# A change to a kernel

A Trainium2 kernel in raw Bass. Each change is traced through the code before it is run; then its result is given, and at the end why.

## The inputs

From the reference program:

~~~python
kernel_name = 'mk_gnn_preln_d2_gnn_r16_206b36'
~~~

The reference program's inputs, by name, type and shape:

~~~text
x: float32 [6250, 128]
src: int32 [200000]
dst: int32 [200000]
edge_attr_16: float32 [200000, 16]
L0_gnn_W1l: float32 [256, 128]
L0_gnn_W1r: float32 [256, 128]
L0_gnn_b1: float32 [256]
L0_gnn_W2l: float32 [128, 256]
L0_gnn_W2r: float32 [128, 256]
L0_gnn_b2: float32 [128]
L0_gnn_gamma: float32 [128]
L0_gnn_beta: float32 [128]
L1_gnn_W: float32 [128, 128]
L1_gnn_W_edge: float32 [16, 128]
L1_gnn_att_src: float32 [4, 32]
L1_gnn_att_dst: float32 [4, 32]
L1_gnn_att_edge: float32 [4, 32]
L1_gnn_bias: float32 [128]
~~~

## The kernel

This version passes the check below. Parts that the changes do not touch are left out, as marked.

~~~python
import itertools
from contextlib import ExitStack
import concourse.bass as bass
import numpy as np
from concourse import mybir
from concourse.alu_op_type import AluOpType as ALU
F32 = mybir.dt.float32
I32 = mybir.dt.int32
BF16 = mybir.dt.bfloat16
I16 = mybir.dt.int16
ACT = mybir.ActivationFunctionType
AX = mybir.AxisListType
DVE_ONLY = (mybir.EngineType.DVE,)
P = 128
N_NODES, D = 6250, 128
N_EDGES, D_EDGE = 200000, 16
D_HID = 256
HEADS, C_HEAD = 4, 32
N_BLK = -(-N_NODES // P)
QUAD = 4
NB = -(-N_BLK // QUAD) * QUAD
TAIL = N_NODES - (N_BLK - 1) * P
J = 15
TRI = 3
NT = J // TRI
MAX_CHUNKS = (N_EDGES + N_BLK * (P - 1)) // P
N_GRP = 2 * -(-MAX_CHUNKS // (2 * J))
KC = -(-N_GRP * J // P)
NK = KC * P
assert NK >= (N_GRP + 1) * J
E_PAD = KC * P * P
# ... lines 32 to 35 left out
BIG = float(2.0 ** 100)
EPS = 1e-5
SLOPE = 0.2
# ... lines 39 to 44 stand in the diff
NG = N_BLK // 7
NPR = -(-N_BLK // 2)
UN_S, UNITS = 16, P // 16
NV = N_BLK * P
NO_ROW = 128.0
assert 2 * N_BLK <= NO_ROW and NO_ROW + 2 * N_BLK <= 256
# ... lines 51 to 53 left out
class Chain:
# ... lines 55 to 63 left out
    def link(self, ins, alone=False):
        self.mark(ins)
        if alone:
            hold(self.eng, self.semaphore, self.count())
        else:
            self.join()
    def end(self):
        assert self.i is None or self.n == self.per, (self.n, self.per)
# ... lines 72 to 81 left out
def build(nc, x, src, dst, edge_attr, W1l, W1r, b1, W2l, W2r, b2, gamma, beta,
          W, W_edge, att_src, att_dst, att_edge, bias, out):
    with ExitStack() as top:
        stages = []
        used, stale, kinds = [], [], {}
        def sb(name, shape, dt=F32, at=top):
            return at.enter_context(nc.sbuf_tensor(f"{name}_{len(stages)}", shape, dt))
        def ps(name, shape, at):
            return at.enter_context(nc.psum_tensor(f"{name}_{len(stages)}", shape, F32))
        def sem(name, at, gathers=False):
            for n in itertools.count():
                h = at.enter_context(nc.semaphore(f"{name}_{len(stages)}" + n * "_"))
                assert h.num not in stale
                if kinds.setdefault(h.num, gathers) == gathers:
                    used.append(h.num)
                    return h
        src_pad = nc.dram_tensor("src_pad", [E_PAD], I32).ap()
        dst_pad = nc.dram_tensor("dst_pad", [E_PAD], I32).ap()
        ae_tab = nc.dram_tensor("ae_tab", [N_EDGES * HEADS + 4 * P * HEADS], F32).ap()
# ... lines 101 to 103 left out
        a_tab = nc.dram_tensor("a_tab", [NSL, P, N_BLK * P], BF16).ap()
# ... lines 105 to 118 left out
        ek4i = sb("ek4i", [P, KC], I32)
        ident = sb("ident", [P, P])
        rowi = sb("rowi", [P, P])
        coli = sb("coli", [P, 1])
        ones = sb("ones", [P, P])
# ... lines 124 to 136 left out
        ACC = sb("ACC", [P, NB, MW])
        AE = sb("AE", [P, HEADS, NK])
        XS = ExitStack()
# ... lines 140 to 145 stand in the diff
        DFREE = sb("DFREE", [P, NOV, P], I16, XS)
        DCOL = sb("DCOL", [P, NOV], F32, XS)
        START = sb("START", [P, N_BLK + 1], F32, XS)
        flat_a = AE[:].rearrange("p h k -> p (h k)")
        flat_c = ACC[:].rearrange("p b f -> p (b f)")
        def stage(body):
            stages.append(body.__name__)
            with ExitStack() as at, nc.Block() as block:
                if stale:
                    @block.sync
                    def _(sp):
                        low = 0
                        while low < len(stale):
                            high = low
                            while high + 1 < len(stale) and stale[high + 1] == stale[high] + 1:
                                high += 1
                            sp.sem_clear(range(stale[low], stale[high] + 1))
                            low = high + 1
# ... lines 164 to 166 left out
        def front(at, block):
# ... lines 168 to 171 left out
            s_we = sem("l_we", at)
            s_w = sem("l_w", at)
            s_x = sem("l_x", at)
# ... lines 175 to 180 stand in the diff
            s_px = sem("l_px", at)
            s_t1 = sem("l_t1", at)
            s_b = [sem(f"l_b{k}", at, gathers=True) for k in range(NG)]
# ... lines 184 to 199 left out
            s_es = [sem(f"e_es{u}", at) for u in range(3)]
            s_ea = sem("e_a", at)
            s_ec = sem("e_c", at)
            s_em = sem("e_m", at)
# ... lines 204 to 207 left out
            X = flat_c[:, 0:NB * D].rearrange("p (b f) -> p b f", b=NB)
            zr = flat_c[:, NB * D:NB * D + 4 * P]
            BROW = flat_a[:, 0:NV].bitcast(I32).rearrange("p (b e) -> p b e", e=P)
            ae_o = flat_a[:, NV:NV + 3 * P].rearrange("p (u e) -> p u e", u=3)
            pieces = SPL[:].rearrange("p b s f -> p (b s f)")
            OHA = pieces[:, 0:KC * P].rearrange("p (c n) -> p c n", c=KC)
            OHB_ = pieces[:, KC * P:KC * (P + N_BLK)].rearrange("p (c n) -> p c n", c=KC)
# ... lines 215 to 225 left out
            first_i = sb("first_i", [P, KC], I32, at)
            key_i = sb("key_i", [P, 2, KC], I32, at)
            key_b = sb("key_b", [P, 2, KC], BF16, at)
# ... lines 229 to 262 left out
            atd = sb("atd", [P, D], F32, at)
            ate = sb("ate", [P, D], F32, at)
# ... lines 265 to 270 stand in the diff
            at_t = sb("at_t", [P, 2, 4, P], F32, at)
            psx = ps("psx", [P, 512], at)
# ... lines 273 to 275 left out
            attr = edge_attr.rearrange("(p e) d -> p (e d)", p=EP)
            aeo = ae_tab[0:N_EDGES * HEADS].rearrange("(p e) -> p e", p=EP)
            n_tail = E_PAD - N_EDGES
            tail_cols = 112
# ... lines 280 to 286 stand in the diff
                    sp.dma_start(first_i[:, 0:KC - 1], dst[0:(KC - 1) * P * P].rearrange("(c p e) -> p c e", p=P, e=P)[:, :, 0]
                                 ).then_inc(s_fd, 16)
                    sp.wait_ge(s_z, 1)
                    sp.dma_start(first_i[0:rows_last, KC - 1:], dst[(KC - 1) * P * P:].rearrange("(r e) -> r e", e=P // 2)[::2, 0:1]
                                 ).then_inc(s_fd, 16)
                sp.dma_start(dst_pad[0:N_EDGES].rearrange("(a b) -> a b", a=400),
                             dst.rearrange("(a b) -> a b", a=400)).then_inc(s_dp, 16)
                sp.dma_start(X[:, 0:full // 2, :], xb[:, 0:full // 2, :]).then_inc(s_x, 16)
                sp.wait_ge(s_z, 2)
                sp.dma_start(X[0:TAIL, full, :], x[full * P:, :]).then_inc(s_x, 16)
# ... lines 297 to 303 stand in the diff
                                 ).then_inc(s_at[t % 4], 16)
                    if t == 6:
                        sp.dma_start(src_pad[0:N_EDGES].rearrange("(a b) -> a b", a=400),
                                     src.rearrange("(a b) -> a b", a=400)).then_inc(s_zt, 16)
                        sp.dma_start(src_pad[N_EDGES:].rearrange("(a b) -> a b", b=tail_cols),
                                     zr[0:tail_rows, 0:tail_cols].bitcast(I32)).then_inc(s_zt, 16)
                    if t == 7:
# ... lines 311 to 313 left out
                        sp.dma_start(ae_tab[N_EDGES * HEADS:].rearrange("(a b) -> a b", a=16),
                                     zr[0:16, 0:P]).then_inc(s_zt, 16)
                    r = t - 3
                    if r >= 0:
# ... lines 318 to 329 stand in the diff
                pool.iota(irow[:], pattern=[[1, P]], base=0, channel_multiplier=0).then_inc(s_id, 1)
                pool.iota(icol[:], pattern=[[0, 1]], base=0, channel_multiplier=1).then_inc(s_id, 1)
# ... lines 332 to 343 left out
            def _(act):
# ... lines 345 to 347 left out
                act.dma_start(ate[:], row.to_broadcast([P, D])).then_inc(s_we, 16)
                act.dma_start(X[:, full // 2:full, :], xb[:, full // 2:, :]).then_inc(s_x, 16)
# ... lines 350 to 354 left out
                for t, a in ((ats, att_src), (atd, att_dst)):
                    row = a.rearrange("h c -> (h c)").rearrange("(o f) -> o f", o=1)
                    act.dma_start(t[:], row.to_broadcast([P, D])).then_inc(s_w, 16)
                for t, a in ((gam, gamma), (bet, beta), (bia, bias)):
                    act.dma_start(t[:], a.rearrange("(o f) -> o f", o=1).to_broadcast([P, D])).then_inc(s_w, 16)
                with nc.allow_non_contiguous_dma(reason="256 words"):
# ... lines 361 to 367 stand in the diff
                        act.copy(at_t[:, t % 2, :, 0:EP], pet[:, t % 2, :, 0:EP]).then_inc(s_ec, 1)
                    if t >= 1:
                        r = t - 1
                        act.wait_ge(s_em, r + 1)
                        if r >= 3:
                            act.wait_ge(s_es[r % 3], 16 * (r // 3))
# ... lines 374 to 380 stand in the diff
                    act.wait_ge(s_rs, k + 1)
                    q = slice(7 * k, 7 * k + 7)
                    act.copy(SPL[:, q, 1], X[:, q]).then_inc(s_h2, 1)
# ... lines 384 to 387 left out
                for b in range(N_BLK, NB):
                    act.activation(H[:, b, 0:D], X[:, b], ACT.Relu, bias=sh[:, b:b + 1], scale=rs[:, b:b + 1])
                for k in range(NG):
                    q = slice(7 * k, 7 * k + 7)
                    for b in range(7 * k, 7 * k + 7):
                        last = act.activation(H[:, b, 0:D], X[:, b], ACT.Relu, bias=sh[:, b:b + 1], scale=rs[:, b:b + 1])
# ... lines 394 to 399 left out
                second(NG - 1)
                more(99)
# ... lines 402 to 408 stand in the diff
                        for n in range(4):
                            mm = pe.transpose(pet[:, t % 2, n, 0:EP], at_in[0:EP, t % 4, n * P:n * P + P],
                                              ident[0:EP, 0:EP])
                        mm.then_inc(s_ea, 1)
                    if t >= 1:
                        r = t - 1
                        pe.wait_ge(s_ec, r + 1)
                        if r == 0:
                            pe.wait_ge(s_bd, 1)
                        if r >= 2:
                            pe.wait_ge(s_eo, r - 1)
                        for n in range(4):
                            mm = pe.matmul(pem[0:EP, r % 2, n * 32:n * 32 + 32], at_t[:, r % 2, n, 0:EP],
                                           BD[:].rearrange("p e h -> p (e h)"), start=True, stop=True)
                        mm.then_inc(s_em, 1)
# ... lines 424 to 430 stand in the diff
                for c in range(KC):
# ... lines 432 to 437 stand in the diff
                pe.wait_ge(s_w, 16 * 11)
                for m in range(2):
                    pe.transpose(psw[:, 0, m * P:m * P + P], wl[:, m, :], ident[:])
                    pe.transpose(psw[:, 0, (2 + m) * P:(3 + m) * P], wr[:, m, :], ident[:])
                    pe.transpose(psw[:, 1, 2 * m * P:(2 * m + 1) * P], w2l[:, m * P:m * P + P], ident[:])
                    mm = pe.transpose(psw[:, 1, (2 * m + 1) * P:(2 * m + 2) * P], w2r[:, m * P:m * P + P], ident[:])
                mm.then_inc(s_wt, 1)
                more(AHEAD - 6)
                pe.wait_ge(s_st, 1)
                pe.matmul(psx[:, 192:192 + N_BLK], S1[:], START[:, 0:N_BLK], start=True, stop=False)
                pe.matmul(psx[:, 192:192 + N_BLK], S2[:], START[:, 1:N_BLK + 1], start=False, stop=True).then_inc(s_nx, 1)
                more(1)
                pe.wait_ge(s_nc, 1)
                pe.matmul(psx[:, 0:N_BLK], EV[:], START[:, 0:N_BLK], start=True, stop=True)
                pe.matmul(psx[:, 64:64 + N_BLK], EV[:], NXT[:], start=True, stop=True)
                pe.matmul(psx[:, 128:128 + N_BLK], OD[:], NXT[:], start=True, stop=True).then_inc(s_pr, 1)
                more(1)
                pe.wait_ge(s_nch, 1)
                pe.matmul(psx[:, 256:256 + N_BLK], lt[:], nch[:], start=True, stop=True)
                pe.matmul(psx[:, 320:320 + N_BLK], ones[:], nch[:], start=True, stop=True).then_inc(s_tri, 1)
                more(99)
            @block.vector
            def _(dve):
                c = Chain(dve, own)
                dve.memset(first_i[:, KC - 1:], SENTINEL).then_inc(s_z, 1)
                dve.memset(X[:, full:, :], 0.0).then_inc(s_z, 1)
                dve.memset(eps[:], EPS)
                dve.memset(BLK[:], 0)
                dve.memset(START[:, N_BLK:], float(N_EDGES))
                dve.memset(cnt[:], 0.0)
                dve.memset(ones[:], 1.0)
# ... lines 469 to 472 left out
                c.link(dve.tensor_scalar(ident[:], rowi[:], coli[:], None, ALU.is_equal))
# ... lines 474 to 481 left out
                dve.memset(T3[:, 0], float(N_EDGES))
# ... lines 483 to 487 left out
                for n, oh, w in ((0, OHA, P), (1, OHB_, N_BLK)):
                    last = dve.tensor_tensor(oh, iob[:, None, 0:w].to_broadcast([P, KC, w]),
                                             key_b[:, n][:, :, None].to_broadcast([P, KC, w]), ALU.is_equal)
# ... lines 491 to 494 left out
                dve.tensor_copy(pg[:], pgi[:])
                c.link(dve.tensor_reduce(mr[:], wm[:, 2].rearrange("p (h c) -> p h c", h=HEADS), AX.X, ALU.add))
# ... lines 497 to 502 stand in the diff
                c.link(dve.tensor_copy(TOT[:], psx[:, 128:128 + N_BLK]))
                c.link(dve.tensor_tensor_scan(INC[:], ones[:, 0:N_BLK], TOT[:], 0.0, ALU.mult, ALU.add))
                c.link(dve.tensor_tensor(INC[:], INC[:], TOT[:], ALU.subtract))
                c.link(dve.tensor_tensor(t1[:], psx[:, 64:64 + N_BLK], INC[:], ALU.add))
                c.link(dve.tensor_scalar(t1[:], t1[:], -1.0, 0.0, ALU.add, ALU.max))
                dve.tensor_copy(t1i[:], t1[:]).then_inc(s_t1, 1)
# ... lines 509 to 514 stand in the diff
                for b in range(NB):
                    last = dve.bn_stats(st[:, b], X[:, b])
                c.link(last)
                scales(dve, c, st, ms[:], nv[:], rs[:], sh[:], sd[:], s_v, s_a, s_r, 0)
                def residual(k):
                    q = slice(7 * k, 7 * k + 7)
                    dve.wait_ge(s_h1, 2 * k + 2)
                    dve.tensor_tensor(X[:, q], H[:, q, 0:D], SPL[:, q, 0], ALU.subtract).then_inc(s_rs, 1)
                def lowest(k):
                    q = slice(7 * k, 7 * k + 7)
                    dve.wait_ge(s_h2, k + 1)
                    dve.tensor_tensor(SPL[:, q, 2], X[:, q], SPL[:, q, 1], ALU.subtract)
                def in_row(k):
                    q = slice(7 * k, 7 * k + 7)
                    dve.wait_ge(s_b[k], 16 * 7)
                    c.link(dve.tensor_tensor(BC[:], BROW[:, q], dcol[:, q][:, :, None].to_broadcast([P, 7, P]), ALU.is_lt))
                    c.link(dve.tensor_reduce(bc[:, q], BC[:], AX.X, ALU.add))
                    dve.scalar_tensor_tensor(START[:, q], t1[:, q], float(P), bc[:, q], ALU.mult, ALU.add
                                             ).then_inc(s_bc, 1)
                def weights():
# ... lines 535 to 540 left out
                    dve.tensor_reduce(WXh[:, :, C_HEAD], wmh[:, 0], AX.X, ALU.add)
                    dve.tensor_reduce(WX[:, XW:], wmh[:, 1], AX.X, ALU.add)
# ... lines 543 to 555 left out
                dve.sem_inc(s_st, 1)
                NX = psx[:, 192:192 + N_BLK]
# ... lines 558 to 566 left out
                sec, end = psx[:, 64:64 + N_BLK], psx[:, 128:128 + N_BLK]
                c.link(dve.tensor_copy(ps_s[:], psx[:, 0:N_BLK]))
# ... lines 569 to 593 left out
                c.link(dve.tensor_copy(TOT[:], psx[:, 320:320 + N_BLK]))
                c.link(dve.tensor_tensor_scan(INC[:], ones[:, 0:N_BLK], TOT[:], 0.0, ALU.mult, ALU.add))
                c.link(dve.tensor_tensor(INC[:], INC[:], TOT[:], ALU.subtract))
                c.link(dve.tensor_tensor(VAL[:, :, 0], psx[:, 256:256 + N_BLK], INC[:], ALU.add))
# ... lines 598 to 610 left out
        def count_sums(at, block):
# ... lines 612 to 666 left out
            order = list(range(EARLY)) + list(range(N_BLK, NSL)) + list(range(EARLY, N_BLK))
            OV0, T0 = EARLY, 8
            assert EARLY % 2 == 0
# ... lines 670 to 677 left out
            NQ = NB // QUAD
            BEHIND = OV0 + NOV + 8
            behind_at = [max(BEHIND + k, QUAD * k + QUAD + NOV + 2) for k in range(NQ - 2)] + [NSL, NSL]
            fetch_at = [t + 3 for t in behind_at]
            assert T0 + 4 + NOV <= OV0 + 4 and all(behind_at[k] > behind_at[k - 1] for k in range(1, NQ - 1))
            @block.sync
            def _(sp):
# ... lines 685 to 692 left out
                for u in range(2):
                    sp.wait_ge(s_sv[u], 8 * NSL)
            @block.gpsimd
            def _(pool):
# ... lines 697 to 709 left out
                done = 0
# ... lines 711 to 735 left out
            def _(act):
                def turned(f):
# ... lines 738 to 740 left out
                    act.copy(LH[:, f % 2], psT[:, 0:2 * P].rearrange("p (n c) -> p n c", n=2)[:, :, :, None]
                             .to_broadcast([P, 2, P, 2])).then_inc(s_lh, 1)
# ... lines 743 to 755 left out
            def _(pe):
# ... lines 757 to 795 left out
                for i in range(NSL):
                    for u in range(UNITS):
# ... lines 798 to 800 left out
                        if u == 3:
                            if i == T0:
                                pe.wait_ge(s_lm, 1)
                                pe.transpose(psC[0:4, 0:NOV], LM[:], ident[0:NOV, 0:NOV]).then_inc(s_lt, 1)
                            if i == T0 + 1:
                                pe.wait_ge(s_cx, 1)
                                pe.transpose(psC[0:NOV, 0:4], CX[:], ident[0:4, 0:4]).then_inc(s_ct, 1)
# ... lines 808 to 823 left out
            def _(dve):
# ... lines 825 to 857 left out
                def rows(i):
# ... lines 859 to 869 left out
                    dve.tensor_reduce(to, psR[:, i % 2, 0:3 * D].rearrange("p (s f) -> p f s", s=3),
                                      AX.X, ALU.add).then_inc(s_rs, 1)
# ... lines 872 to 920 left out
                for i in range(NSL):
                    for u in range(UNITS):
# ... lines 923 to 925 left out
                        if u == 3:
                            if 0 <= i - 3 - OV0 < NOV:
                                whole(i - 3 - OV0)
                            for k in range(NQ - 2):
# ... lines 930 to 937 left out
                rows(NSL - 2)
                rows(NSL - 1)
                behind(NQ - 2)
                behind(NQ - 1)
        stage(count_sums)
        def hidden(at, block):
# ... lines 944 to 946 left out
            assert (NP2 - 2) % HU == 0
# ... lines 948 to 968 left out
            def _(sp):
                sp.dma_start(b2all[:], b2.rearrange("(o f) -> o f", o=1).to_broadcast([P, D])).then_inc(s_r, 16)
            @block.gpsimd
            def _(pool):
                pool.wait_ge(s_r, 16)
                with pool.Fori(0, NP2) as t:
                    hold(pool, s_s, t + 1)
                    pair = bass.ds(t * PAIR, PAIR)
                    pool.tensor_tensor(H[:, pair, 0:D], H[:, pair, 0:D],
                                       b2all[:, None, :].to_broadcast([P, PAIR, D]), ALU.add).then_inc(s_b, 1)
# ... lines 979 to 1006 left out
            def _(pe):
                def turn(t, u, fresh=False):
# ... lines 1009 to 1012 left out
                    for n in range(PAIR):
                        pe.transpose(pt[:, u, n * P:n * P + P], A2[:, u, n], ident[:])
                        mm = pe.transpose(pt[:, u, (PAIR + n) * P:(PAIR + n + 1) * P], H2[:, u, n], ident[:])
# ... lines 1016 to 1032 left out
                pe.sem_inc(s_p, 1)
                pe.sem_inc(s_h, 1)
                pe.sem_inc(s_o, 2)
# ... lines 1036 to 1048 left out
            def _(dve):
                def mean(t, u):
                    dve.tensor_tensor(A2[:, u], ACC[:, bass.ds(t * PAIR, PAIR), 0:D],
                                      RCNT[:, bass.ds(t * PAIR, PAIR)][:, :, None].to_broadcast([P, PAIR, D]),
# ... lines 1053 to 1067 left out
                dve.sem_inc(s_y, 2)
# ... lines 1069 to 1085 left out
        def product_and_norm(at, block):
            NQ = NB // QUAD
# ... lines 1088 to 1095 left out
            s_gi = sem("g_i", at)
# ... lines 1097 to 1121 left out
            s_p = sem("q_p", at)
            s_x = sem("q_x", at)
            s_ag = [sem(f"q_ag{k}", at, gathers=True) for k in range(2)]
# ... lines 1125 to 1130 stand in the diff
            lt = sb("lt", [N_BLK, N_BLK], F32, at)
            equ = sb("equ", [N_BLK, N_BLK], F32, at)
            scol = sb("scol", [N_BLK, 1], F32, at)
# ... lines 1134 to 1152 left out
            X = sb("X", [P, 3, QUAD, D], F32, at)
# ... lines 1154 to 1156 left out
            sd = sb("sd", [P, QUAD], F32, at)
            rs = sb("rs", [P, 2, QUAD], F32, at)
            sh = sb("sh", [P, 2, QUAD], F32, at)
# ... lines 1160 to 1167 stand in the diff
            pw = ps("pw", [P, 2, 512], at)
            pe_a = ps("pe_a", [P, 512], at)
            full = N_BLK - 1
            xb = x[0:full * P].rearrange("(b p) f -> p b f", p=P)
            tab = x_tab.rearrange("(b p) f -> p b f", p=P)
# ... lines 1173 to 1179 stand in the diff
            def blocks(q):
                return slice(QUAD * q, QUAD * q + width(q))
            @block.sync
            def _(sp):
                for i, t in enumerate(order):
# ... lines 1185 to 1191 left out
                    for n in range(KC):
                        if i == columns[n] + 6:
                            sp.wait_ge(s_gy, n + 1)
                            low = max(n * P - 1, 0)
                            sp.dma_start(KL[:, n % 2, (n == 0):], KEY[P - 1:P, low:n * P + P]).then_inc(s_gl[n % 2], 16)
                    o = i - 4
                    if 0 <= o < NOV:
# ... lines 1199 to 1204 stand in the diff
                    n = 1 if q < NQ - 1 else 1
                    pool.wait_ge(s_xl[q % 3], 16 * (q // 3 + n))
                    pool.tensor_tensor(X[:, q % 3], X[:, q % 3], bet[:, None, :].to_broadcast([P, QUAD, D]), ALU.add
                                       ).then_inc(s_b, 1)
                flat = ae_tab.rearrange("(o e) -> o e", o=1)
                def edge_terms(n):
                    if n >= 2:
                        pool.wait_ge(s_at, n - 1)
                    pool.indirect_dma_start(aer[:, n % 2, :], None, flat, bass.IndirectOffsetOnAxis(
                        ap=ek4i[:, n:n + 1], axis=1)).then_inc(s_ag[n % 2], 16)
                def bias(q):
                    pool.wait_ge(s_h, q + 1)
                    pool.tensor_tensor(X[:, q % 3], X[:, q % 3], bia[:, None, :].to_broadcast([P, QUAD, D]), ALU.add
                                       ).then_inc(s_bi, 1)
                flat_s = src_pad.rearrange("(o e) -> o e", o=1)
                flat_d = dst_pad.rearrange("(o e) -> o e", o=1)
                def chunk_rows(n):
                    pool.wait_ge(s_gi, n + 1)
# ... lines 1223 to 1229 stand in the diff
                pool.wait_ge(s_rt, 16 * NOV)
                for q in range(NQ):
                    if q >= 2:
# ... lines 1233 to 1237 left out
                        beta(q)
                    if q >= 2:
# ... lines 1240 to 1245 stand in the diff
            def _(act):
                def load(q):
                    if q >= 3:
                        act.wait_ge(s_xk[q % 3], 16 * (q // 3))
                    if q < NQ - 1:
                        act.dma_start(X[:, q % 3], xb[:, QUAD * q:QUAD * q + QUAD, :]).then_inc(s_xl[q % 3], 16)
                    else:
                        act.dma_start(X[0:TAIL, q % 3, 0], x[full * P:, :]).then_inc(s_xl[q % 3], 16)
# ... lines 1254 to 1257 left out
                def norm(q):
# ... lines 1259 to 1266 left out
                    for b in range(width(q)):
                        last = act.activation(V[:, b], X[:, q % 3, b], ACT.Relu, bias=sh[:, 1, b:b + 1],
                                              scale=rs[:, 1, b:b + 1])
                    last.then_inc(s_h, 1)
                def keep(q):
                    act.wait_ge(s_bi, q + 1)
                    act.dma_start(x_keep[:, QUAD * q:QUAD * q + QUAD, :], X[:, q % 3]).then_inc(s_xk[q % 3], 16)
# ... lines 1274 to 1277 left out
                def turned(n):
# ... lines 1279 to 1281 left out
                    act.copy(AEP[:, n % 2], pe_a[:]).then_inc(s_ac, 1)
                    act.wait_ge(s_ac, n + 1)
                    act.dma_start(ae_t[:, :, n * P:(n + 1) * P], AEP[:, n % 2].rearrange("p (h k) -> p h k", h=HEADS)
# ... lines 1285 to 1287 left out
                for i in range(NSL):
                    for q in range(NQ - 1):
                        if i == ends[q] + 1:
                            norm(q)
                        if i == ends[q] + 2 and q + 2 < NQ:
# ... lines 1293 to 1297 left out
                    if i in turns:
                        turned(turns.index(i))
                norm(NQ - 1)
                for q in range(NQ):
                    if ends[q] + 4 >= NSL:
                        keep(q)
                    if ends[q] + 5 >= NSL:
                        store(q)
                act.wait_ge(s_xt, 16 * NQ)
                for k in range(3):
                    act.wait_ge(s_xk[k], 16 * ((NQ - k + 2) // 3))
                for k in range(2):
                    act.wait_ge(s_as[k], 16 * ((KC - k + 1) // 2))
            @block.tensor
            def _(pe):
# ... lines 1313 to 1320 left out
                def turn(q):
# ... lines 1322 to 1324 left out
                    for b in range(width(q)):
                        mm = pe.transpose(pt[:, b * P:b * P + P], V[:, b], ident[:])
# ... lines 1327 to 1335 left out
                def turn_edges(n):
# ... lines 1337 to 1339 left out
                    row = aer[:, n % 2, :].rearrange("k (e h) -> k h e", h=HEADS)
                    for h in range(HEADS):
                        mm = pe.transpose(pe_a[:, h * P:h * P + P], row[:, h], ident[:])
                    mm.then_inc(s_at, 1)
                def blocks_of_chunks(n):
                    pe.wait_ge(s_ge, n + 1)
                    pe.matmul(psg[:, 0:2], GE[:], dq[:], start=True, stop=True)
                    pe.matmul(psg[:, P:2 * P], ones[0:N_BLK, :], GE[:], start=True, stop=True).then_inc(s_gk, 1)
                def turn_chunks(n):
                    pe.wait_ge(s_gf, n + 1)
                    for m in range(3):
                        mm = pe.transpose(psg[:, P + m * P:P + m * P + P], rowsf[:, m], ident[:])
                    mm.then_inc(s_gt, 1)
                def chunk_starts(step):
                    if step == 0:
                        pe.matmul(psg[0:N_BLK, 0:1], START[:, 0:N_BLK], ident[:, 0:1], start=True, stop=True)
                        pe.matmul(psg[0:N_BLK, 1:2], START[:, 1:N_BLK + 1], ident[:, 0:1], start=True, stop=True
# ... lines 1357 to 1363 left out
                for i in range(NSL):
# ... lines 1365 to 1367 left out
                    for h in range(N_BLK):
# ... lines 1369 to 1371 left out
                        if h == 30:
                            if i < 3:
                                chunk_starts(i)
                            for n in range(KC):
# ... lines 1376 to 1379 left out
                        if h == 8 and i in turns:
                            turn_edges(turns.index(i))
                        if h == 24 and 1 <= i <= NOV:
                            combine(i - 1)
                        if h == 40:
                            for q in range(NQ):
# ... lines 1386 to 1392 left out
                for q in range(NQ - 2, NQ):
# ... lines 1394 to 1396 left out
            def _(dve):
                c = Chain(dve, own)
                def rows(i):
# ... lines 1400 to 1410 left out
                    dve.tensor_reduce(to, psR[:, i % 2, 0:3 * D].rearrange("p (s f) -> p f s", s=3),
                                      AX.X, ALU.add).then_inc(s_rs, 1)
# ... lines 1413 to 1417 left out
                def normed(q):
# ... lines 1419 to 1433 left out
                    c.link(dve.tensor_tensor(U[:, 0:w], U[:, 0:w], gam[:, None, :].to_broadcast([P, w, D]), ALU.mult))
                    dve.wait_ge(s_b, q + 1)
                    dve.tensor_tensor(X[:, q % 3, 0:w], X[:, q % 3, 0:w], U[:, 0:w], ALU.add).then_inc(s_f, 1)
                    dve.wait_ge(s_f, q + 1)
                    for b in range(w):
                        last = dve.bn_stats(st[:, b], X[:, q % 3, b])
# ... lines 1440 to 1445 left out
                def store(q):
# ... lines 1447 to 1454 left out
                    quad = slice(QUAD * q, QUAD * q + QUAD)
                    dve.tensor_tensor(SELF[:, quad], H[:, quad].rearrange("p b (h c) -> p b h c", h=HEADS)[:, :, :, C_HEAD],
                                      ADST[:, quad], ALU.add)
                def chunk_starts(step):
                    if step == 0:
# ... lines 1460 to 1462 left out
                        dve.tensor_tensor(equ[:], ident[0:N_BLK, 0:N_BLK], equ[:], ALU.subtract)
# ... lines 1464 to 1480 left out
                def columns_of(n):
                    return slice(n * P, n * P + P)
                def chunk_blocks(n):
                    dve.tensor_scalar(GE[:], rowi[0:N_BLK, :], float(n * P), nchc[:], ALU.add, ALU.is_ge).then_inc(s_ge, 1)
                def chunk_edges(n):
                    dve.wait_ge(s_gk, n + 1)
                    c.link(dve.tensor_scalar(ek[:], psg[:, 0:1], tcol[:], float(n * P * P), ALU.add, ALU.add))
                    c.link(dve.tensor_scalar(ek[:], ek[:], float(N_EDGES), None, ALU.min))
                    dve.tensor_copy(eki[:, n % 2, 0:1], ek[:])
                    dve.tensor_scalar(eki[:, n % 2, 1:2], ek[:], 1.0, None, ALU.add)
                    dve.tensor_scalar(ek4i[:, n:n + 1], ek[:], float(HEADS), None, ALU.mult).then_inc(s_gi, 1)
# ... lines 1492 to 1497 left out
                def chunk_keys(n):
# ... lines 1499 to 1504 left out
                    c.link(dve.tensor_scalar(KEY[:, k], KEY[:, k], P - 0.5, None, ALU.min))
                    dve.tensor_copy(REL[:, k], KEY[:, k])
# ... lines 1507 to 1512 stand in the diff
                    low = n * P + (n == 0)
                    dve.tensor_tensor(LINK[:, low:n * P + P], KL[:, n % 2, (n == 0):P], KEY[0:1, low:n * P + P], ALU.subtract)
                    dve.tensor_tensor(WHOLE[:, k], KEY[0:1, k], KL[:, n % 2, 1:], ALU.subtract)
                for i in range(NSL):
                    if i < 4:
                        chunk_starts(i)
                    for n in range(KC):
# ... lines 1520 to 1527 left out
                    for n in range(KC):
                        if i == columns[n]:
                            chunk_blocks(n)
                    if i == columns[-1] + 6:
                        dve.tensor_copy(BLK[:, 2:N_GRP + 2, 0:J],
# ... lines 1533 to 1538 stand in the diff
                        if i == ends[q] + 4:
                            store(q)
                    for q in range(NQ):
# ... lines 1542 to 1544 left out
                turned(NQ - 2)
                normed(NQ - 1)
                store(NQ - 2)
                turned(NQ - 1)
                store(NQ - 1)
        stage(product_and_norm)
        XS.close()
        def attention(at, block):
            R = J * HEADS
            UN = 12
            assert N_GRP % UN == 0
# ... lines 1556 to 1626 left out
            assert J == 15
# ... lines 1628 to 1654 left out
            def _(act):
                def keys(g):
                    act.copy(KB[:], KEY[:, bass.ds(g * J, J)][:, None, :].to_broadcast([P, HEADS, J])
# ... lines 1658 to 1695 left out
            def _(pe):
                def turn_one_hot(g, u, banks):
                    for n in banks:
# ... lines 1699 to 1701 left out
                        for j in range(4 * n, min(4 * n + 4, J)):
                            mm = pe.transpose(pt[:, n % 2, (j % 4) * P:(j % 4 + 1) * P], OH[:, u % 4, j, :], ident[:])
                        if n == NF - 1:
                            hold(pe, s_kb, g + 1)
                            mm = pe.transpose(pk, KB[:].rearrange("p h j -> p (h j)"), ident[:])
# ... lines 1707 to 1724 left out
                pe.sem_inc(s_x, 1)
                for h in range(HEADS):
                    mm = pe.transpose(pt[0:NB, 0, h * P:h * P + P], ADST[:, :, h], ident[:])
# ... lines 1728 to 1739 left out
                def step(i, u, g):
                    hold(pe, s_l, g + 2)
                    pe.transpose(pl, L[:].rearrange("p h j -> p (h j)"), ident[:]).then_inc(s_lt, 1)
# ... lines 1743 to 1759 left out
                    pe.transpose(pc[:, 192:192 + R], CM[:], ident[0:R, 0:R]).then_inc(s_rt, 1)
# ... lines 1761 to 1771 left out
            def _(dve):
# ... lines 1773 to 1805 left out
                for signal, n in ((s_ms, 2), (s_te, 2), (s_mk, 1), (s_l, 1)):
                    dve.sem_inc(signal, n)
# ... lines 1808 to 1824 left out
                for signal, n in ((s_c, 3 * TRI), (s_fx, 1), (s_p, 1), (s_mp, 1)):
                    dve.sem_inc(signal, n)
# ... lines 1827 to 1915 left out
        def finish(at, block):
            NQ = NB // QUAD
# ... lines 1918 to 1924 left out
            s_x = [sem(f"f_x{k}", at) for k in range(NQ)]
            shape = [P, NB, HEADS]
            sl = sb("sl", shape, F32, at)
            mr = sb("mr", shape, F32, at)
# ... lines 1929 to 1933 left out
            X = sb("X", [P, NB, D], F32, at)
# ... lines 1935 to 1998 left out
            def _(sp):
                full = N_BLK - 1
                o = out[0:full * P].rearrange("(b p) f -> p b f", p=P)
                for q in range(NQ):
                    sp.dma_start(X[:, blocks(q), :], x_keep[:, blocks(q), :]).then_inc(s_x[q], 16)
                for q in range(NQ - 1):
                    sp.wait_ge(s_d, q + 1)
                    sp.dma_start(o[:, blocks(q), :], X[:, blocks(q), :]).then_inc(s_t, 16)
                sp.wait_ge(s_d, NQ)
                sp.dma_start(out[full * P:, :], X[0:TAIL, full, :]).then_inc(s_t, 16)
                sp.wait_ge(s_t, 16 * NQ)
# ... lines 2010 to 2026 left out
~~~

## The check

Each version is built for the chip and then run in the instruction-level simulator with its race detector on. The run must end, and the outputs must be finite and agree with the reference within bounds. A version can fail by a data race, a semaphore race, a deadlock, NaN or inf, wrong values, a read of memory that it has not written, or a refusal by the build. The simulator fills memory that was never written with NaN and refuses most reads of bytes that still belong to an earlier tile.

## Change 1, to the kernel above

~~~diff
--- before.py
+++ after.py
@@ -39,6 +39,8 @@
 EP, ES = 125, 32
 E_STEPS = N_EDGES // (EP * ES)
 assert E_STEPS * EP * ES == N_EDGES
+E_FIRST = 26
+E_REST = E_STEPS - E_FIRST
 NOV = -(-(N_EDGES // P) // P)
 NSL = N_BLK + NOV
 assert NSL % 2 == 0 and N_BLK % 7 == 0
@@ -140,6 +142,7 @@
         H = sb("H", [P, NB, XW], F32, XS)
         SPL = sb("SPL", [P, NB, 3, D], BF16, XS)
         lastp = sb("lastp", [P, 1], F32, XS)
+        MB = sb("MB", [P, HEADS, D_EDGE], F32, XS)
         VAL = sb("VAL", [P, N_BLK, 4], F32, XS)
         OVI = sb("OVI", [P, N_BLK], I32, XS)
         OVG_I = sb("OVG_I", [P, N_BLK], I32, XS)
@@ -175,6 +178,7 @@
             s_z = sem("l_z", at)
             s_id = sem("l_id", at)
             s_bd = sem("l_bd", at)
+            s_md = sem("l_md", at)
             s_oh = sem("l_oh", at)
             s_hi = sem("l_hi", at)
             s_hc = sem("l_hc", at)
@@ -265,6 +269,7 @@
             wm = sb("wm", [P, 3, D], F32, at)
             mr = sb("mr", [P, HEADS], F32, at)
             m8 = sb("m8", [P, 8], F32, at)
+            md = sb("md", [D_EDGE, HEADS, D_EDGE], F32, at)
             pg = sb("pg", [P, 1], F32, at)
             pgi = sb("pgi", [P, 1], I32, at)
             at_in = sb("at_in", [P, 4, ES * D_EDGE], F32, at)
@@ -280,7 +285,7 @@
             tail_rows = n_tail // tail_cols
             assert tail_rows * tail_cols == n_tail and tail_rows <= P
             rows_last = -(-N_EDGES // P) - (KC - 1) * P
-            AHEAD = 34
+            AHEAD = 22
             @block.sync
             def _(sp):
                 with nc.allow_non_contiguous_dma(reason="one edge of a row"):
@@ -297,7 +302,7 @@
                 sp.wait_ge(s_io, 3)
                 sp.dma_start(dst_pad[N_EDGES:].rearrange("(a b) -> a b", b=tail_cols),
                              padt[0:tail_rows, 0:tail_cols]).then_inc(s_dp, 16)
-                for t in range(E_STEPS):
+                for t in range(E_FIRST):
                     if t >= 4:
                         sp.wait_ge(s_ea, t - 3)
                     sp.dma_start(at_in[0:EP, t % 4, :], attr[:, t * ES * D_EDGE:(t + 1) * ES * D_EDGE]
@@ -318,12 +323,12 @@
                         sp.wait_ge(s_eo, r + 1)
                         sp.dma_start(aeo[:, r * ES * HEADS:(r + 1) * ES * HEADS], ae_o[0:EP, r % 3, :]
                                      ).then_inc(s_es[r % 3], 16)
-                for r in range(E_STEPS - 3, E_STEPS):
+                for r in range(E_FIRST - 3, E_FIRST):
                     sp.wait_ge(s_eo, r + 1)
                     sp.dma_start(aeo[:, r * ES * HEADS:(r + 1) * ES * HEADS], ae_o[0:EP, r % 3, :]
                                  ).then_inc(s_es[r % 3], 16)
                 for u in range(3):
-                    sp.wait_ge(s_es[u], 16 * ((E_STEPS - u + 2) // 3))
+                    sp.wait_ge(s_es[u], 16 * ((E_FIRST - u + 2) // 3))
                 sp.wait_ge(s_zt, 16 * 5)
             @block.gpsimd
             def _(pool):
@@ -361,7 +366,7 @@
                     act.dma_start(b1c[:], b1.rearrange("(m p) -> p m", p=P)).then_inc(s_w, 16)
                 done = [0]
                 def edges(t):
-                    if t < E_STEPS:
+                    if t < E_FIRST:
                         act.wait_ge(s_ea, t + 1)
                         if t >= 2:
                             act.wait_ge(s_em, t - 1)
@@ -374,7 +379,7 @@
                         act.copy(ae_o[0:EP, r % 3, :], pem[0:EP, r % 2, 0:ES * HEADS]).then_inc(s_eo, 1)
                 def more(n):
                     for _ in range(n):
-                        if done[0] <= E_STEPS:
+                        if done[0] <= E_FIRST:
                             edges(done[0])
                             done[0] += 1
                 def second(k):
@@ -402,7 +407,7 @@
             @block.tensor
             def _(pe):
                 def edges(t):
-                    if t < E_STEPS:
+                    if t < E_FIRST:
                         pe.wait_ge(s_at[t % 4], 16 * (t // 4 + 1))
                         if t >= 2:
                             pe.wait_ge(s_ec, t - 1)
@@ -424,7 +429,7 @@
                 done = [0]
                 def more(n):
                     for _ in range(n):
-                        if done[0] <= E_STEPS:
+                        if done[0] <= E_FIRST:
                             edges(done[0])
                             done[0] += 1
                 pe.wait_ge(s_oh, 1)
@@ -432,6 +437,9 @@
                     mm = pe.matmul(psx[:, 0:N_BLK], OHA[:, c], OHB_[:, c], start=(c == 0), stop=(c == KC - 1))
                 mm.then_inc(s_hi, 1)
                 pe.wait_ge(s_hc, 1)
+                pe.wait_ge(s_md, 1)
+                pe.matmul(psx[:, 384:384 + HEADS * D_EDGE], ones[0:D_EDGE, :], md[:].rearrange("k h d -> k (h d)"),
+                          start=True, stop=True)
                 pe.matmul(psx[:, 64:64 + N_BLK], lt[:], HIST[:], start=True, stop=True)
                 pe.matmul(psx[:, 128:128 + N_BLK], ones[:], HIST[:], start=True, stop=True).then_inc(s_px, 1)
                 more(6)
@@ -497,6 +505,9 @@
                 c.link(dve.tensor_scalar(m8[:], rowi[:, 0:8], pg[:], None, ALU.is_equal))
                 dve.tensor_tensor(BD[:], m8[:, :, None].to_broadcast([P, 8, HEADS]),
                                   mr[:, None, :].to_broadcast([P, 8, HEADS]), ALU.mult).then_inc(s_bd, 1)
+                dve.tensor_tensor(md[:], mr[0:D_EDGE, :, None].to_broadcast([D_EDGE, HEADS, D_EDGE]),
+                                  ident[0:D_EDGE, None, 0:D_EDGE].to_broadcast([D_EDGE, HEADS, D_EDGE]), ALU.mult
+                                  ).then_inc(s_md, 1)
                 dve.wait_ge(s_hi, 1)
                 dve.tensor_copy(HIST[:], psx[:, 0:N_BLK]).then_inc(s_hc, 1)
                 dve.wait_ge(s_px, 1)
@@ -509,6 +520,7 @@
                 dve.tensor_scalar(S1[:], rowi[:], 1.0, coli[:], ALU.add, ALU.is_equal)
                 dve.tensor_scalar(S2[:], rowi[:], 1.0 - P, coli[:], ALU.add, ALU.is_equal)
                 dve.tensor_copy(identb[:], ident[:])
+                dve.tensor_copy(MB[:].rearrange("p h d -> p (h d)"), psx[:, 384:384 + HEADS * D_EDGE])
                 dve.tensor_scalar(lastp[:], coli[:], P - 1.0, None, ALU.is_equal)
                 dve.wait_ge(s_z, 2)
                 dve.wait_ge(s_x, 48)
@@ -1125,6 +1137,10 @@
             s_at = sem("q_at", at)
             s_ac = sem("q_ac", at)
             s_as = [sem(f"q_as{k}", at) for k in range(2)]
+            s_el = [sem(f"q_el{k}", at) for k in range(3)]
+            s_ed = sem("q_ed", at)
+            s_em = sem("q_em", at)
+            s_es = [sem(f"q_es{k}", at) for k in range(3)]
             own = sem("q_own", at)
             A = [flat_tile(0), flat_tile(1)]
             HALF = (N_BLK + 1) // 2
@@ -1160,8 +1176,13 @@
             U = sb("U", [P, QUAD, D], F32, at)
             V = sb("V", [P, QUAD, D], F32, at)
             HT = sb("HT", [P, QUAD * P], F32, at)
-            aer = sb("aer", [P, 2, P * HEADS], F32, at)
-            AEP = sb("AEP", [P, 2, HEADS * P], F32, at)
+            room = sb("room", [P, 4, P * HEADS], F32, at)
+            aer, AEP = room[:, 0:2], room[:, 2:4]
+            at_in = room[:, 0:3].rearrange("p u (e d) -> p u e d", d=D_EDGE)
+            ae_o = room[:, 3, 0:3 * ES * HEADS].rearrange("p (u e h) -> p u e h", u=3, h=HEADS)
+            prod = sb("prod", [P, 2, ES // 2, D_EDGE], F32, at)
+            attr = edge_attr.rearrange("(p e) d -> p e d", p=EP)
+            aeo = ae_tab[0:N_EDGES * HEADS].rearrange("(p e h) -> p e h", p=EP, h=HEADS)
             psR = ps("psR", [P, 2, 512], at)
             psC = ps("psC", [P, 512], at)
             pt = ps("pt", [P, 512], at)
@@ -1173,7 +1194,8 @@
             order = list(range(N_BLK, NSL)) + list(range(N_BLK))
             ends = [NOV + min(QUAD * q + QUAD, N_BLK) - 1 for q in range(NQ)]
             columns = [6 + 4 * n for n in range(KC)]
-            turns = [10 + 4 * n for n in range(KC)]
+            turns = [max(10 + 4 * n, E_REST + 4 + 2 * n) for n in range(KC)]
+            assert turns[-1] < NSL
             LAST_I = NSL - 1
             def width(q):
                 return min(QUAD, N_BLK - QUAD * q)
@@ -1199,6 +1221,16 @@
                         sp.wait_ge(s_rp, o + 1)
                         sp.dma_start(r_tab[o * P:(o + 1) * P], RP[:, o % 2]).then_inc(s_rt, 16)
                         sp.wait_ge(s_rt, 16 * (o + 1))
+                    e = i - 3
+                    if 0 <= e < E_REST:
+                        sp.wait_ge(s_ed, e + 1)
+                        sp.dma_start(aeo[:, (E_FIRST + e) * ES:(E_FIRST + e + 1) * ES, :], ae_o[0:EP, e % 3]
+                                     ).then_inc(s_es[e % 3], 16)
+                    if i < E_REST:
+                        if i >= 3:
+                            sp.wait_ge(s_ed, i - 2)
+                        sp.dma_start(at_in[0:EP, i % 3], attr[:, (E_FIRST + i) * ES:(E_FIRST + i + 1) * ES, :]
+                                     ).then_inc(s_el[i % 3], 16)
             @block.gpsimd
             def _(pool):
                 def beta(q):
@@ -1223,7 +1255,8 @@
                     for m, (tab_, k) in enumerate(((flat_s, 0), (flat_d, 0), (flat_d, 1))):
                         pool.indirect_dma_start(rows3[:, n % 2, m, :], None, tab_, bass.IndirectOffsetOnAxis(
                             ap=eki[:, n % 2, k:k + 1], axis=1)).then_inc(s_gg[n % 2], 16)
-                    edge_terms(n)
+                FIRST_Q = (E_REST - NOV) // QUAD + 2
+                assert 2 * (NQ - FIRST_Q) >= KC
                 beta(0)
                 for n in range(3):
                     chunk_rows(n)
@@ -1240,6 +1273,13 @@
                         bias(q - 2)
                     if 2 <= q and q + 1 < KC:
                         chunk_rows(q + 1)
+                    if q == FIRST_Q:
+                        for k in range(3):
+                            pool.wait_ge(s_es[k], 16 * ((E_REST - k + 2) // 3))
+                    if q >= FIRST_Q:
+                        for n in range(2 * (q - FIRST_Q), min(2 * (q - FIRST_Q) + 2, KC)):
+                            pool.wait_ge(s_gi, n + 1)
+                            edge_terms(n)
                 bias(NQ - 2)
                 bias(NQ - 1)
             @block.scalar
@@ -1507,6 +1547,22 @@
                     c.link(dve.tensor_tensor(KEY[:, k], KEY[:, k], BK[:], ALU.add))
                     dve.tensor_scalar(KEY[:, k], KEY[:, k], 2 * BIG, None, ALU.mult).then_inc(s_gy, 1)
                     dve.wait_ge(s_gy, n + 1)
+                def edges(e):
+                    dve.wait_ge(s_el[e % 3], 16 * (e // 3 + 1))
+                    if e >= 3:
+                        dve.wait_ge(s_es[e % 3], 16 * (e // 3))
+                    for n in range(4):
+                        h, low = 2 * (n // 2), n % 2 * (ES // 2)
+                        part = slice(low, low + ES // 2)
+                        if n >= 1 or e >= 1:
+                            dve.wait_ge(s_em, 4 * e + n)
+                        c.link(dve.tensor_tensor(
+                            prod[0:EP], at_in[0:EP, e % 3, part][:, None].to_broadcast([EP, 2, ES // 2, D_EDGE]),
+                            MB[0:EP, h:h + 2][:, :, None, :].to_broadcast([EP, 2, ES // 2, D_EDGE]), ALU.mult))
+                        dve.tensor_reduce(ae_o[0:EP, e % 3, part, h:h + 2].rearrange("p e h -> p h e"), prod[0:EP],
+                                          AX.X, ALU.add).then_inc(s_em, 1)
+                    dve.wait_ge(s_em, 4 * e + 4)
+                    dve.sem_inc(s_ed, 1)
                 def chunk_links(n):
                     k = columns_of(n)
                     dve.wait_ge(s_gl[n % 2], 16 * (n // 2 + 1))
@@ -1533,6 +1589,8 @@
                                         blk_row[:, 0:N_GRP * J].rearrange("o (g j) -> o g j", j=J))
                     if 1 < i <= NOV + 1:
                         whole(i - 2)
+                    if i < E_REST:
+                        edges(i)
                     for q in range(NQ):
                         if i == ends[q] + 3:
                             turned(q)
~~~

### Trace

1. Hunks in order.
- Constants: E_FIRST = 26, E_REST = 24.
- `MB` in XS: 256 B per partition.
- Front: semaphore `s_md`, buffer `md` [16, 4, 16]; AHEAD goes from 34 to 22.
- SP, ACT and PE edge loops in front stop at E_FIRST.
- PE: one extra matmul into `psx[:, 384:448]` after waits on `s_hc` and `s_md`.
- DVE front: writes `md`, and copies PSUM into `MB`.
- Product stage: eight semaphores; `room` replaces `aer` and `AEP`, with `at_in` and `ae_o` as aliases; `prod` is added.
- `turns` moves later. SP gains an edge load and store per step. Pool moves `edge_terms` to q >= FIRST_Q. DVE gains `edges(i)`.

2. Numbers. E_STEPS = 200000/4000 = 50. N_BLK = 49, NB = 52, NQ = 13, NOV = ceil(1562/128) = 13, NSL = 62. MAX_CHUNKS = 1611, N_GRP = 108, KC = 13. FIRST_Q = 11//4 + 2 = 4, and 2*(13-4) = 18 >= 13 holds. `turns` = 28, 30, ..., 46 (n = 9), 50, 54, 58, and 58 < 62. The values are distinct, so `turns.index(i)` is sound.

3. Front counts. SP issues t = 0..25. The loop stores r = 0..22 and the tail stores r = 23, 24, 25. Final waits: u=0 gives 28//3 = 9, u=1 gives 9, u=2 gives 26//3 = 8. The residues of 0..25 number 9, 9, 8. ACT and PE run `edges(0)` to `edges(26)`, the last doing only r = 25. The counts agree.

4. Could AHEAD = 22 starve ACT? PE now runs 22 calls before `wait_ge(s_st, 1)`. If ACT needs PE step 22 before finishing something DVE must have before `sem_inc(s_st, 1)`, there is a cycle. ACT's intermediate `more` calls lie in lines left out (384 to 387, 394 to 399). This stays unresolved; no printed line closes a cycle.

5. Is `md` right? `mr` is reduced from `wm[:, 2]` under a link, and `pg` picks the group of 16 partitions for `m8`, so rows 0..15 carry edge feature d = p. `md[k,h,d] = mr[k,h] * ident[k,d]`. The matmul `ones[0:16].T @ md` gives `mr[d,h]` on all 128 partitions. K = 16 on both operands, both starting at partition 0; N = 64. `ident` was linked at its creation. `s_md` rides on the writing instruction.

6. PSUM `psx`. The new matmul starts after `s_hc`, which fires when the HIST read is done, so the same-bank DVE read has ended. Its `start=True` clears bits for the bank, but the earlier OHA group has stopped and been read. The following groups use columns 64 and 128, each one matmul. Columns 384:448 miss 256:305 and 320:369, and end inside the 512. Reader: the `MB` copy comes after `dve.wait_ge(s_px, 1)`, and that increment is on a later matmul; the Trainium skill says MATMULs complete in program order. PE next writes `psx` after `s_st`, which DVE raises after several links, so the copy has finished. DVE meets no new wait between `s_bd` and the HIST copy, so PE's `s_md` wait is satisfiable.

7. `MB` lifetime. It is written in front, read in product, and freed at `XS.close()` after product. The stages are separate blocks. It closes.

8. `room` shapes. One slot is P*HEADS = 512 floats and ES*D_EDGE = 512, so `at_in` fills slots 0..2. `ae_o` is 3*32*4 = 384 floats of slot 3. `room` is 8192 B, equal to the old `aer` plus `AEP`. `prod` adds 2*16*16*4 = 2048 B, so the stage grows about 2.3 KB with MB. The total cannot be formed from the printed lines.

9. SP and DVE handshake. SP i=0,1,2 loads slots 0,1,2. DVE `edges(0)` waits `s_el[0]` >= 16, runs four parts and raises `s_ed` to 1. SP i=3 waits `s_ed` >= 1, stores e=0, then loads step 3 into slot 0. DVE `edges(3)` waits `s_el[0]` >= 32 and `s_es[0]` >= 16: both were issued at SP i=3, before any wait on `edges(3)`. Middle, e=12: `s_el[0]` >= 80, `s_es[0]` >= 64, covering stores 0, 3, 6, 9. Last: the load at i=23; the store of e=23 at i=26 under `s_ed` >= 24. Each semaphore has one DMA in flight: load i follows `s_ed` >= i-2, which follows DVE's wait on the previous load of that slot; store e follows DVE's wait on store e-3. No shared-count ambiguity.

10. DVE read after write. `prod` is written under `c.link`, so the reduce sees it. The next product waits `s_em` >= 4e+n, meaning the previous reduce has completed: for e=1, n=0 it is 4, reached by e=0. `s_ed` is a sequencer increment, but it follows `wait_ge(s_em, 4e+4)`, so it does signal completion. The skill's warning on trailing increments is met.

11. Values and patterns. For n=0..3, h = 0, 0, 2, 2 and low = 0, 16, 0, 16: all heads and edges covered. The product pattern is [125, 2, 16, 16], three free dimensions; the reduce leaves [125, 2, 16], matching the "p h e" view. All SBUF tensor inputs start at partition 0. Store columns (26+e)*32 continue those of front, up to 50*32 = 1600 = 200000/125.

12. Alias handover to `aer`. At q = 4 Pool waits each `s_es[k]` >= 16*8; e = 0..23 gives 8 per residue. That implies all stores have read slot 3, all `s_ed` increments, hence all reads of slots 0..2. `edge_terms(0)` may then overwrite slot 0. `AEP[:, 0]` (slot 2) and `AEP[:, 1]` (slot 3) are written by ACT after `s_at`, which follows `s_ag`, hence after Pool's wait. The same wait makes DRAM `ae_tab` complete before the gathers.

13. Pool and PE order. PE at i=28, h=8 waits for gather 0, which needs SP i=26, `bias(2)` (`norm(2)` at ACT i=25) and `chunk_rows(5)`, which needs `s_gi` >= 6. columns[5] = 26, so `chunk_edges(5)` must be reachable before PE passes step 28. Formerly the tightest margin was columns+4; now it is columns+2. The exact steps of `blocks_of_chunks` and `chunk_edges` are in left-out lines (1376 to 1379, 1520 to 1527). If PE does its part at columns+1 or earlier and DVE follows without needing PE step 28, it closes. The same margin of 2 recurs for n = 2, 4, 6, 8 (columns 30, 34, 38, 42 against 32, 36, 40, 44).

14. Later Pool waits. `edge_terms(3)` at q=5 needs `s_at` >= 2, from PE i=30. `edge_terms(5)` needs PE i=34, before `keep(4)` at i=36 (and `bias(4)` is issued earlier). `edge_terms(7)` needs i=38, `edge_terms(9)` i=42, `edge_terms(11)` i=46, `edge_terms(12)` i=50. `beta(8)` is free after i=42, with normalisation of quad 8 due after ends[8] = 48. `chunk_rows(12)` is free after i=50 and columns[12] = 54. No cycle here.

15. SP's other waits. Its `s_ed` >= i-2 needs DVE at i-3, and the `s_rp` wait for o = i-4 needs `whole(o)` at DVE i-2. DVE `edges(i)` waits on SP step i, whose `s_gy` wait sits before it and is served by `chunk_keys`, called by DVE two steps earlier. No cycle is visible.

16. Weighing. No printed line shows a race, wrong value or illegal operand. The riskiest new access is the gather into `aer` over `at_in`, closed by `pool.wait_ge(s_es[k], 16 * ((E_REST - k + 2) // 3))`. The remaining risk is a hang, from step 13's narrower margin or step 4's AHEAD, both resting on unseen lines. The forecast is a pass, with a hang as the likeliest alternative.

Verdict before the run: it passes the check (chance of passing: 70 in 100).

### Result

The version passed the check. It also gave the right result on a Trainium2 chip.

## Why change 1 passed

A near version read memory that it had not written, or went out of bounds:

~~~text
RuntimeError: Attempt to read data for sbuf tensor ek4i_0 (id: 18) accessed memory that's uninitialized
~~~

From that version to this one:

~~~diff
--- before.py
+++ after.py
@@ -1279,4 +1279,5 @@
                     if q >= FIRST_Q:
                         for n in range(2 * (q - FIRST_Q), min(2 * (q - FIRST_Q) + 2, KC)):
+                            pool.wait_ge(s_gi, n + 1)
                             edge_terms(n)
                 bias(NQ - 2)
~~~

The place that could most easily have broken is the index operand of the moved gather. `edge_terms(n)` reads `ek4i[:, n:n + 1]`, which DVE's `chunk_edges(n)` writes with `.then_inc(s_gi, 1)`. Before the change the call stood inside `chunk_rows(n)`, behind `pool.wait_ge(s_gi, n + 1)`. Now it runs in pairs from q = 4, while `chunk_rows(q + 1)` guarantees only `s_gi` >= q + 2.

That covers n up to 10. At q = 9 `chunk_rows(10)` gives 11, but n = 11 needs 12. At q = 10 `chunk_rows(11)` gives 12, but n = 12 needs 13. The other wait, `s_at` >= n - 1, does not help: for n = 11 it is met by the turn at step 46, while `columns[11]` is 50. For n = 12 it is met at step 50, while `columns[12]` is 54.

The near version differs only by the missing `pool.wait_ge(s_gi, n + 1)`, and its message names `ek4i_0` as uninitialized. The column is likely 11, since the message gives none. The rule is from the code and the message: an offset column must be written before the gather reads it; here that is waited for through its own writer's count.

On the `room` alias, the `s_es` waits at `FIRST_Q` order the gather behind every store and `ae_o` or `at_in` read.

The trace in hindsight. The forecast was right. Step 12 decided it for the `room` alias and `ae_tab`, and its counts recompute. The trace never tested who writes `ek4i` before the moved gather, the risk that the near run exposes.

Step 14 is false in "chunk_rows(12) is free after i=50". `edge_terms(12)` at q = 10 comes first and waits for `s_gi` >= 13, as `chunk_rows(12)` itself does, so neither is free before `columns[12]` = 54. Its step for `edge_terms(11)`, "i=46", counts only `s_at`; the `s_gi` >= 12 wait holds it until 50 or later.

The pass settles the hang doubts of steps 4 and 13, both of which rested on left-out lines.

To carry over. When a gather is moved out of the helper whose wait guarded its index tile, recount for the last trips which semaphore value is guaranteed there, against the step at which each index column is written.
